# A change to a kernel

A Trainium2 kernel in Tile for eight cores. Each change is traced through the code before it is run; then its result is given, and at the end why.

## The inputs

From the reference program:

~~~python
kernel_name = 'mk_cond_seq_d2_seqx_r4_610567'
~~~

The reference program's inputs, by name, type and shape, before any split over the cores:

~~~text
x: bfloat16 [8, 256, 288]
cond_1152: bfloat16 [8, 288]
L0_cond_qkv_w: bfloat16 [288, 864]
L0_cond_qkv_b: bfloat16 [864]
L0_cond_proj_w: bfloat16 [288, 288]
L0_cond_proj_b: bfloat16 [288]
L0_cond_fc1_w: bfloat16 [288, 1152]
L0_cond_fc1_b: bfloat16 [1152]
L0_cond_fc2_w: bfloat16 [1152, 288]
L0_cond_fc2_b: bfloat16 [288]
L0_cond_ada_w: bfloat16 [288, 1728]
L0_cond_ada_b: bfloat16 [1728]
L1_cond_g1: bfloat16 [1]
L1_cond_g2: bfloat16 [1]
L1_cond_qkv_w: bfloat16 [864, 288]
L1_cond_qkv_b: bfloat16 [864]
L1_cond_qg: bfloat16 [1]
L1_cond_kg: bfloat16 [1]
L1_cond_proj_w: bfloat16 [288, 288]
L1_cond_proj_b: bfloat16 [288]
L1_cond_fc1_w: bfloat16 [1152, 288]
L1_cond_fc1_b: bfloat16 [1152]
L1_cond_fc2_w: bfloat16 [288, 1152]
L1_cond_fc2_b: bfloat16 [288]
L1_cond_ada_w: bfloat16 [1728, 288]
L1_cond_ada_b: bfloat16 [1728]
~~~

## The kernel

This version passes the check below. Lines that stand in the diff are not repeated here, as marked.

~~~python
import math
import concourse.tile as tile
import concourse.bass as bass
from concourse import mybir
from concourse.masks import make_identity
dt = mybir.dt
A = mybir.ActivationFunctionType
O = mybir.AluOpType
X = mybir.AxisListType.X
BF = dt.bfloat16
F32 = dt.float32
# ... lines 12 to 135 stand in the diff
                rs = tmp.tile([128, 1], F32, name="rs")
                if layer == 0:
                    V.bn_stats(st[:], xr[:, t, :])
                    V.bn_aggr(mv[:], st[:])
                    S.activation(rs[:], mv[:, 1:2], A.Ln, bias=epst[:])
                    S.activation(rs[:], rs[:], A.Exp, scale=-0.5)
                    V.tensor_scalar(xn[:, t, :], xr[:, t, :], mv[:, 0:1], rs[:], O.subtract, O.mult)
                else:
# ... lines 144 to 202 stand in the diff
            for i in range(8):
                T.transpose(pt[:, i].rearrange("p j d -> p (j d)"), grp(2, slice(0, 128), i), ident[:])
            V.tensor_copy(ve[:, :, :, 0:DH], pt[:, :, :, 0:DH])
            for ih in range(2):
                for q in range(2):
                    for jl in range(2):
                        for i in range(4):
# ... lines 210 to 268 stand in the diff
                sp = pb.tile([128, 2, 2, 256], F32, name="pb")
                for kt in range(2):
                    for j in range(2):
# ... lines 272 to 278 stand in the diff
                    for t in range(2):
                        for kt in range(2):
# ... lines 281 to 378 stand in the diff
~~~

## The check

Each version is built for the chip and then run in the instruction-level simulator with its race detector on. The run must end, and the outputs must be finite and agree with the reference within bounds. A version can fail by a data race, a semaphore race, a deadlock, NaN or inf, wrong values, a read of memory that it has not written, or a refusal by the build. The simulator fills memory that was never written with NaN and refuses most reads of bytes that still belong to an earlier tile. Tile gives a tile its slot at its first write; tiles of one tag take their slots in the order in which the code first writes them, while other ready work may be reordered; a deadlock over slots is found when the kernel is built.

## Change 1, to the kernel above

~~~diff
--- before.py
+++ after.py
@@ -12,124 +12,144 @@
 D = 288
 H = 16
 DH = 18
+GROUPS = [list(range(8))]
 def input_shard_spec():
     b = ("core_a", "core_b", "hbm")
-    return {"x": (b, None, None), "cond_1152": (b, None)}
+    return {
+        "x": (b, None, None),
+        "L1_cond_qkv_w": (b, None),
+        "L1_cond_proj_w": (b, None),
+        "L1_cond_ada_w": (b, None),
+        "L1_cond_ada_b": (b,),
+    }
+def view(base, *dims):
+    return bass.AP(tensor=base.tensor, offset=base.offset, ap=[list(base.ap[0])] + [list(d) for d in dims])
 def kernel(tc, ins, outs):
     nc = tc.nc
     V, S, T, G = nc.vector, nc.scalar, nc.tensor, nc.gpsimd
+    KC = (96, 96, 97)
     with tc.sbuf_pool(name="cst", bufs=1) as cst, \
          tc.sbuf_pool(name="wts", bufs=1) as wts, \
          tc.sbuf_pool(name="act", bufs=1) as act, \
          tc.sbuf_pool(name="tmp", bufs=3) as tmp, \
+         tc.tile_pool(name="drm", bufs=1, space=bass.MemoryType.DRAM) as drm, \
          tc.psum_pool(name="pb", bufs=2) as pb, \
          tc.psum_pool(name="pm", bufs=2) as pm, \
          tc.psum_pool(name="pv", bufs=2) as pv:
         xbf = act.tile([128, 2, D], BF, name="xbf")
-        nc.sync.dma_start(out=xbf[:], in_=ins["x"][0].rearrange("(t p) d -> p t d", p=128))
-        cT = cst.tile([96, 3], BF, name="cT")
-        nc.sync.dma_start(out=cT[:], in_=ins["cond_1152"][0].rearrange("(c p) -> p c", p=96))
-        def kxn(name, src, bias, n, eng=nc.sync, split=None, pad=0):
-            w = wts.tile([97, 3, n + pad], BF, name=name)
-            if pad:
-                G.memset(w[:, :, n:n + pad], 0.0)
-            v = src.rearrange("(c p) d -> p c d", p=96)
-            for lo, hi in (split or [(0, n)]):
-                eng.dma_start(out=w[0:96, :, lo:hi], in_=v[:, :, lo:hi])
-            eng.dma_start(out=w[96:97, 2, 0:n], in_=bias[:].unsqueeze(0))
-            return w
-        ada0 = kxn("ada0", ins["L0_cond_ada_w"], ins["L0_cond_ada_b"], 6 * D, nc.sync, [(0, 2 * D), (2 * D, 6 * D)])
-        wqkv0 = kxn("wqkv0", ins["L0_cond_qkv_w"], ins["L0_cond_qkv_b"], 3 * D, nc.scalar, pad=16)
+        xv = ins["x"][0].rearrange("(m b f u) d -> b m f (u d)", m=8, b=2, f=8)
+        for b in range(2):
+            nc.sync.dma_start(out=xbf[64 * b:64 * b + 64].rearrange("p u d -> p (u d)"), in_=xv[b])
+        call = cst.tile([8, D], BF, name="call")
+        nc.sync.dma_start(out=call[:], in_=ins["cond_1152"][:, :])
+        dpid = V.partition_id()
+        def rows96(t, src, lo=0, hi=None, eng=nc.sync):
+            eng.dma_start(out=t[0:96, :, lo:hi], in_=src.rearrange("(c p) d -> p c d", p=96)[:, :, lo:hi])
+        def row(dst, src, eng=nc.sync):
+            eng.dma_start(out=dst, in_=src[:].unsqueeze(0))
+        wqkv0 = wts.tile([97, 3, 3 * D + 16], BF, name="wqkv0")
+        G.memset(wqkv0[:, :, 3 * D:], 0.0)
+        rows96(wqkv0, ins["L0_cond_qkv_w"], 0, 3 * D, nc.scalar)
+        ada0 = wts.tile([97, 3, 6 * D], BF, name="ada0")
+        rows96(ada0, ins["L0_cond_ada_w"], 0, 2 * D)
+        row(wqkv0[96:97, 2, 0:3 * D], ins["L0_cond_qkv_b"], nc.scalar)
+        row(ada0[96:97, 2, :], ins["L0_cond_ada_b"])
+        sq_ = wts.tile([108, D], BF, name="sq_")
+        nc.sync.dma_start(out=sq_[:], in_=ins["L1_cond_qkv_w"][:, :])
+        sp_ = wts.tile([36, D], BF, name="sp_")
+        nc.sync.dma_start(out=sp_[:], in_=ins["L1_cond_proj_w"][:, :])
+        sa_ = wts.tile([108, 2, D], BF, name="sa_")
+        nc.sync.dma_start(out=sa_[:], in_=ins["L1_cond_ada_w"].rearrange("(c p) d -> p c d", p=108))
+        pid = nc.sync.partition_id()
+        s1_ = wts.tile([128, 2, D], BF, name="s1_")
+        nc.sync.dma_start(out=s1_[:, 0, :], in_=ins["L1_cond_fc1_w"][bass.ds(pid * 128, 128), :])
+        nc.sync.dma_start(out=s1_[:, 1, :], in_=ins["L1_cond_fc1_w"][1024:1152, :])
+        s2_ = wts.tile([96, 3, 2, 128], BF, name="s2_")
+        f2v = ins["L1_cond_fc2_w"].rearrange("(c p) d -> p c d", p=96)
+        nc.sync.dma_start(out=s2_[:, :, 0, :], in_=f2v[:, :, bass.ds(pid * 128, 128)])
+        nc.sync.dma_start(out=s2_[:, :, 1, :], in_=f2v[:, :, 1024:1152])
+        aT1 = wts.tile([97, 3, 216], BF, name="aT1")
+        row(aT1[96:97, 2, :], ins["L1_cond_ada_b"])
         wp0 = wts.tile([72, 4, D], BF, name="wp0")
-        nc.sync.dma_start(out=wp0[:], in_=ins["L0_cond_proj_w"].rearrange("(c p) d -> p c d", p=72))
+        wpv = ins["L0_cond_proj_w"].rearrange("(g f u d) n -> u g f d n", g=2, f=4, u=2)
+        for c in range(4):
+            nc.sync.dma_start(out=wp0[:, c, :], in_=wpv[c // 2, c % 2])
         bp0 = wts.tile([1, D], BF, name="bp0")
-        nc.sync.dma_start(out=bp0[:], in_=ins["L0_cond_proj_b"][:].unsqueeze(0))
-        w10 = kxn("w10", ins["L0_cond_fc1_w"], ins["L0_cond_fc1_b"], 4 * D)
+        row(bp0[:], ins["L0_cond_proj_b"])
+        rows96(ada0, ins["L0_cond_ada_w"], 2 * D, 6 * D)
+        w10 = wts.tile([97, 3, 4 * D], BF, name="w10")
+        rows96(w10, ins["L0_cond_fc1_w"], 0, 4 * D)
+        row(w10[96:97, 2, :], ins["L0_cond_fc1_b"])
         w20 = wts.tile([128, 9, D], BF, name="w20")
         nc.sync.dma_start(out=w20[:], in_=ins["L0_cond_fc2_w"].rearrange("(c p) d -> p c d", p=128))
         b20 = wts.tile([1, D], BF, name="b20")
-        nc.sync.dma_start(out=b20[:], in_=ins["L0_cond_fc2_b"][:].unsqueeze(0))
-        def rows(name, src, n):
-            k = n // 128 if n % 128 == 0 else None
-            p = 128 if k else 96
-            w = wts.tile([p, n // p, src.shape[1]], BF, name=name)
-            nc.sync.dma_start(out=w[:], in_=src.rearrange("(c p) d -> p c d", p=p))
-            return w
-        rada1 = rows("rada1", ins["L1_cond_ada_w"], 6 * D)
-        rqkv1 = rows("rqkv1", ins["L1_cond_qkv_w"], 3 * D)
-        rp1 = rows("rp1", ins["L1_cond_proj_w"], D)
-        r11 = rows("r11", ins["L1_cond_fc1_w"], 4 * D)
-        r21 = rows("r21", ins["L1_cond_fc2_w"], D)
-        def kxn_t(name, bias, n, pad=0):
-            w = wts.tile([97, 3, n + pad], BF, name=name)
-            if pad:
-                G.memset(w[:, :, n:n + pad], 0.0)
-            nc.sync.dma_start(out=w[96:97, 2, 0:n], in_=bias[:].unsqueeze(0))
-            return w
-        ada1 = kxn_t("ada1", ins["L1_cond_ada_b"], 6 * D)
-        wqkv1 = kxn_t("wqkv1", ins["L1_cond_qkv_b"], 3 * D, 16)
-        wp1 = kxn_t("wp1", ins["L1_cond_proj_b"], D)
-        w11 = kxn_t("w11", ins["L1_cond_fc1_b"], 4 * D)
-        w21 = wts.tile([128, 9, D], BF, name="w21")
+        row(b20[:], ins["L0_cond_fc2_b"])
+        NR = 272
+        wA = wts.tile([97, 8, 3, NR], BF, name="wA")
+        for lo, n, nm in ((0, 108, "qkv"), (108, 128, "fc1"), (236, 36, "proj")):
+            nc.sync.dma_start(out=wA[96:97, :, 2, lo:lo + n],
+                              in_=ins["L1_cond_%s_b" % nm][0:8 * n].rearrange("(o r n) -> o r n", o=1, r=8))
+        w18 = wts.tile([97, 3, 128], BF, name="w18")
+        row(w18[96:97, 2, :], ins["L1_cond_fc1_b"][1024:1152])
+        w2A = wts.tile([128, 8, D], BF, name="w2A")
+        w28 = wts.tile([128, D], BF, name="w28")
         b21 = wts.tile([1, D], BF, name="b21")
-        nc.sync.dma_start(out=b21[:], in_=ins["L1_cond_fc2_b"][:].unsqueeze(0))
+        row(b21[:], ins["L1_cond_fc2_b"])
         gv = cst.tile([128, 4], BF, name="gv")
         for i, n in enumerate(("g1", "g2", "qg", "kg")):
             nc.sync.dma_start(out=gv[:, i:i + 1], in_=ins["L1_cond_" + n][:].unsqueeze(0).to_broadcast([128, 1]))
         S.preload_act_table_set("natural_log_exp_and_others")
         ident = cst.tile([128, 128], BF, name="ident")
         make_identity(nc, ident[:])
-        mask = cst.tile([128, 128], BF, name="mask")
-        i8 = cst.tile([128, 8], F32, name="i8")
-        V.tensor_reduce(i8[:], ident[:].rearrange("p (k m) -> p m k", m=8), X, O.add)
-        V.tensor_copy(mask[:].rearrange("p (h m) -> p h m", m=8), i8[:].unsqueeze(1).to_broadcast([128, H, 8]))
         epst = cst.tile([128, 1], F32, name="epst")
         V.memset(epst[:], 1e-6)
-        ones = cst.tile([1, 128], BF, name="ones")
+        ln256 = cst.tile([128, 1], F32, name="ln256")
+        V.memset(ln256[:], 0.5 * math.log(65536.0))
+        ones = cst.tile([96, 128], BF, name="ones")
         V.memset(ones[:], 1.0)
-        sel = cst.tile([128, 8, 32], BF, name="sel")
+        sel = cst.tile([128, 4, 16], BF, name="sel")
         V.memset(sel[:], 0.0)
-        selT = cst.tile([32, 8, 128], BF, name="selT")
         for j in range(4):
-            b = sel[32 * j:32 * j + DH, 0, j:j + 1]
-            V.memset(bass.AP(tensor=b.tensor, offset=b.offset, ap=[list(b.ap[0]), [36, 8]]), 1.0)
-        for i in range(8):
-            pt = pm.tile([32, 128], BF, name="pm")
-            T.transpose(pt[:], sel[:, i, :], ident[:])
-            V.tensor_copy(selT[:, i, :], pt[:])
-        e = cst.tile([96, 3], F32, name="e")
-        S.activation(e[:], cT[:], A.Exp, scale=-1.0)
+            V.memset(view(sel[32 * j:32 * j + DH, 0, j:j + 1], [20, 4]), 1.0)
+        selT = cst.tile([16, 4, 128], BF, name="selT")
+        oh = cst.tile([128, H, 8], BF, name="oh")
+        nb = cst.tile([128, 128], BF, name="nb")
+        for j in range(4):
+            r = slice(32 * j, 32 * j + 32)
+            G.tensor_copy(oh[r], ident[r, 32 * j:32 * j + 8].unsqueeze(1).to_broadcast([32, H, 8]))
+        G.tensor_scalar(nb[:], oh[:].rearrange("p a m -> p (a m)"), -1.0, 1e30, O.add, O.mult)
+        perm = cst.tile([128, 4, 128], BF, name="perm")
+        for j in range(4):
+            for r in range(4):
+                s = j ^ r
+                G.tensor_copy(view(perm[:, j, 64 * (s & 1) + 8 * (s >> 1):][:, 0:1], [16, 4], [1, 8]),
+                              view(ident[:, 8 * r:8 * r + 1], [32, 4], [1, 8]))
+        pt = pm.tile([96, 3, 8], BF, name="pm")
+        for c in range(3):
+            T.transpose(pt[:, c, :], call[:, 96 * c:96 * c + 96], ident[0:8, 0:8])
+        e = cst.tile([96, 3, 8], F32, name="e")
+        S.activation(e[:], pt[:], A.Exp, scale=-1.0)
         V.tensor_scalar(e[:], e[:], 1.0, None, O.add)
         V.reciprocal(e[:], e[:])
+        scA = cst.tile([97, 3, 8], BF, name="scA")
+        V.memset(scA[96:97], 1.0)
+        V.tensor_tensor(scA[0:96], pt[:], e[:], O.mult)
         sc = cst.tile([97, 3], BF, name="sc")
-        V.memset(sc[96:97, :], 1.0)
-        V.tensor_tensor(sc[0:96, :], cT[:], e[:], O.mult)
+        V.tensor_copy(sc[:].unsqueeze(2), scA[:, :, bass.ds(dpid, 1)])
         def ada_cols(w, mts, out):
             p = pm.tile([96, 18], F32, name="pm")
             for mt in mts:
                 for c in range(3):
-                    k = 97 if c == 2 else 96
-                    T.matmul(p[:, mt:mt + 1], lhsT=w[0:k, c, mt * 96:(mt + 1) * 96], rhs=sc[0:k, c:c + 1],
+                    T.matmul(p[:, mt:mt + 1], lhsT=w[0:KC[c], c, mt * 96:(mt + 1) * 96], rhs=sc[0:KC[c], c:c + 1],
                              start=(c == 0), stop=(c == 2))
             V.tensor_copy(out[:, mts[0]:mts[-1] + 1], p[:, mts[0]:mts[-1] + 1])
-        def gate_bc(w, mt, out, tanh):
-            p = pm.tile([128, D], F32, name="pm")
-            for c in range(3):
-                k = 97 if c == 2 else 96
-                T.matmul(p[:], lhsT=sc[0:k, c:c + 1].to_broadcast([k, 128]), rhs=w[0:k, c, mt * 96:mt * 96 + D],
-                         start=(c == 0), stop=(c == 2))
-            if tanh:
-                t = tmp.tile([128, D], F32, name="gt")
-                S.activation(t[:], p[:], A.Exp, scale=2.0)
-                V.tensor_scalar(t[:], t[:], 1.0, None, O.add)
-                V.reciprocal(t[:], t[:])
-                V.tensor_scalar(out[:], t[:], -2.0, 1.0, O.mult, O.add)
-            else:
-                V.tensor_copy(out[:], p[:])
         xr = act.tile([128, 2, D], F32, name="xr")
         V.tensor_copy(xr[:], xbf[:])
         def normed_T(layer, onep, shift):
             xn = tmp.tile([128, 2, D], BF, name="xn")
+            hT = tmp.tile([97, 3, 256], BF, name="hT")
+            V.memset(hT[96:97, 2, :], 1.0)
+            pt = pm.tile([96, 3, 256], BF, name="pm")
             for t in range(2):
                 st = tmp.tile([128, 6], F32, name="st")
                 mv = tmp.tile([128, 2], F32, name="mv")
@@ -144,59 +164,59 @@
                     sq = tmp.tile([128, D], F32, name="sq")
                     S.activation(sq[:], xr[:, t, :], A.Square, accum_out=rs[:])
                     V.tensor_scalar(rs[:], rs[:], 1e-24, None, O.max)
-                    S.activation(rs[:], rs[:], A.Ln)
-                    S.activation(rs[:], rs[:], A.Exp, scale=-0.5)
+                    S.activation(rs[:], rs[:], A.Ln, scale=65536.0)
+                    S.activation(rs[:], rs[:], A.Exp, scale=-0.5, bias=ln256[:])
                     V.tensor_scalar(xn[:, t, :], xr[:, t, :], rs[:], None, O.mult)
-            hT = tmp.tile([97, 3, 256], BF, name="hT")
-            V.memset(hT[96:97, 2, :], 1.0)
-            pt = pm.tile([96, 3, 256], BF, name="pm")
-            for t in range(2):
                 for c in range(3):
                     T.transpose(pt[:, c, t * 128:(t + 1) * 128], xn[:, t, c * 96:(c + 1) * 96], ident[:])
             for c in range(3):
-                V.tensor_scalar(hT[0:96, c, :], pt[:, c, :], onep[:, c:c + 1], shift[:, c:c + 1], O.mult, O.add)
+                if c == 1:
+                    S.activation(hT[0:96, c, :], pt[:, c, :], A.Identity, scale=onep[:, c:c + 1], bias=shift[:, c:c + 1])
+                else:
+                    V.tensor_scalar(hT[0:96, c, :], pt[:, c, :], onep[:, c:c + 1], shift[:, c:c + 1], O.mult, O.add)
             return hT
-        def proj_heads(p, hT, wqkv, col0, a):
-            for c in range(3):
-                k = 97 if c == 2 else 96
-                for j in range(4):
-                    o = col0 + (4 * a + j) * DH
-                    T.matmul(p[32 * j:32 * j + 32, :], lhsT=wqkv[0:k, c, o:o + 32], rhs=hT[0:k, c, :],
-                             start=(c == 0), stop=(c == 2))
-        def attn0(hT, wqkv, wp, g1):
-            qkv = act.tile([128, 3, H, 64], BF, name="qkv0")
+        def attn0(hT, wp, bp):
+            qkv = act.tile([128, 3, 4, 4, 64], BF, name="qkv0")
             n = 0
             for s in (1, 0, 2):
-                p = pb.tile([128, 4, 256], F32, name="pb")
+                p = pb.tile([128, 4, 4, 64], F32, name="pb")
                 for a in range(4):
-                    proj_heads(p[:, a, :], hT, wqkv, s * D, a)
-                dst = qkv[:, s].rearrange("p (a jj) t -> p a jj t", jj=4)
-                for j in range(4):
-                    for jj in range(4):
-                        o, i = dst[32 * j:32 * j + 32, :, jj, :], p[32 * jj:32 * jj + 32, :, 64 * j:64 * j + 64]
+                    for c in range(3):
+                        for jj in range(4):
+                            o = s * D + (4 * a + jj) * DH
+                            rhs = view(hT[0:KC[c], c, 64 * jj:64 * jj + 1], [-128 if jj & 2 else 128, 2],
+                                       [-64 if jj & 1 else 64, 2], [1, 64])
+                            T.matmul(p[32 * jj:32 * jj + 32, a], lhsT=wqkv0[0:KC[c], c, o:o + 32], rhs=rhs,
+                                     start=(c == 0), stop=(c == 2))
+                for r in range(4):
+                    w = {0: 128, 2: 64}.get(r, 32)
+                    for q in range(0, 128, w):
+                        q2 = 32 * ((q // 32) ^ r)
+                        o, i = qkv[q:q + w, s, :, r, :], p[q2:q2 + w, :, r, :]
                         if n % 2:
                             S.copy(o, i)
                         else:
                             V.tensor_copy(o, i)
                         n += 1
-            def grp(s, rows, i):
-                b = qkv[rows, s, 0, i:i + 1]
-                return bass.AP(tensor=b.tensor, offset=b.offset, ap=[list(b.ap[0]), [8, 128]])
+            def grp(s, rows, f):
+                return view(qkv[rows, s, 0, 0, f:f + 1], [8, 128])
             o = [pv.tile([128, 16, DH + 1], F32, name="pv") for _ in range(2)]
             pes = {}
             for ih in range(2):
                 sp = [pb.tile([128, 2, 4, 128], F32, name="pb") for _ in range(2)]
+                for j in range(4):
+                    r = slice(32 * j, 32 * j + 8)
+                    T.matmul(sp[j // 2][:, j % 2], lhsT=oh[r].rearrange("p a m -> p (a m)"),
+                             rhs=nb[r].unsqueeze(1).to_broadcast([8, 4, 128]), start=True, stop=False)
                 for i in range(4):
                     for j in range(4):
                         r = slice(32 * j, 32 * j + DH)
                         T.matmul(sp[j // 2][:, j % 2, i, :], lhsT=grp(1, r, 4 * ih + i), rhs=grp(0, r, 4 * ih + i),
-                                 start=True, stop=True)
+                                 start=False, stop=(i == 3))
                 for q in range(2):
-                    pe = tmp.tile([128, 8, 128], BF, name="pe")
+                    pe = tmp.tile([128, 8, 128], BF, name="pe", bufs=4)
                     S.activation(pe[:], sp[q][:].rearrange("p a i c -> p (a i) c"), A.Exp, scale=DH ** -0.5)
-                    pn = tmp.tile([128, 8, 128], BF, name="pn", bufs=4)
-                    V.scalar_tensor_tensor(pn[:], pe[:], 3e38, mask[:].unsqueeze(1).to_broadcast([128, 8, 128]), O.min, O.mult)
-                    pes[ih, q] = pn
+                    pes[ih, q] = pe
             ve = act.tile([128, 8, 4, DH + 1], BF, name="ve")
             V.memset(ve[:, :, :, DH:DH + 1], 1.0)
             pt = pm.tile([128, 8, 4, 32], BF, name="pm")
@@ -210,59 +230,62 @@
                             T.matmul(o[q][:, jl * 8 + ih * 4 + i, :], lhsT=pes[ih, q][:, jl * 4 + i, :],
                                      rhs=ve[:, 4 * ih + i, 2 * q + jl, :], start=True, stop=True)
             at = tmp.tile([128, 2, 2, 8, DH], BF, name="at")
-            for q in range(2):
-                rc = tmp.tile([128, H, 1], F32, name="rc")
-                V.reciprocal(rc[:], o[q][:, :, DH:DH + 1])
-                V.tensor_tensor(at[:, q].rearrange("p a i d -> p (a i) d"), o[q][:, :, 0:DH], rc[:].to_broadcast([128, H, DH]), O.mult)
-            aT = tmp.tile([72, 2, 2, H, 4, 4], BF, name="aT0")
-            pt = pm.tile([72, 2, 4, 128], BF, name="pm")
-            for j in range(4):
-                for hf in range(2):
-                    T.transpose(pt[:, hf, j, :], at[:, j // 2, j % 2, 4 * hf:4 * hf + 4, :].rearrange("p i d -> p (i d)"), ident[:])
-            for hf in range(2):
-                for ml in range(2):
-                    src = pt[:, hf].rearrange("p j (h mh ml) -> p h j mh ml", mh=4, ml=2)[:, :, :, :, ml]
-                    V.tensor_copy(aT[:, hf, ml], src)
+            for u in range(2):
+                rc = tmp.tile([128, 2, 8, 1], F32, name="rc")
+                ou = o[u][:].rearrange("p (b f) d -> p b f d", b=2)
+                V.reciprocal(rc[:], ou[:, :, :, DH:DH + 1])
+                V.tensor_tensor(at[:, :, u], ou[:, :, :, 0:DH], rc[:].to_broadcast([128, 2, 8, DH]), O.mult)
+            aT = tmp.tile([72, 4, 256], BF, name="aT0")
+            pt = pm.tile([72, 4, 256], BF, name="pm")
+            for b in range(2):
+                for c in range(4):
+                    T.transpose(pt[:, c, 128 * b:128 * b + 128],
+                                at[:, b, c // 2, 4 * (c % 2):4 * (c % 2) + 4, :].rearrange("p f d -> p (f d)"),
+                                perm[:, 2 * (c // 2) + b, :])
+                (V.tensor_copy if b else S.copy)(aT[:, :, 128 * b:128 * b + 128], pt[:, :, 128 * b:128 * b + 128])
             for t in range(2):
                 p = pv.tile([128, D], F32, name="pv")
                 for c in range(4):
-                    T.matmul(p[:], lhsT=aT[:, c % 2, c // 2, 8 * t:8 * t + 8].rearrange("p h j m -> p (h j m)"), rhs=wp[:, c, :],
-                             start=(c == 0), stop=False)
-                T.matmul(p[:], lhsT=ones[:], rhs=bp0[:], start=False, stop=True)
-                u = tmp.tile([128, D], F32, name="u")
-                V.tensor_tensor(u[:], p[:], g1[:], O.mult)
-                V.tensor_tensor(xr[:, t, :], xr[:, t, :], u[:], O.add)
-        def attn1(hT, wqkv, wp, g1):
+                    T.matmul(p[:], lhsT=aT[:, c, t * 128:(t + 1) * 128], rhs=wp[:, c, :], start=(c == 0), stop=False)
+                T.matmul(p[:], lhsT=ones[0:1, :], rhs=bp[:], start=False, stop=True)
+                V.tensor_tensor(xr[:, t, :], xr[:, t, :], p[:], O.add)
+        def attn1(hT, wp):
             qk = act.tile([128, 4, 2, 256], BF, name="qk")
-            for g in range(4):
-                p = pm.tile([128, 2, 256], F32, name="pm")
-                for s in range(2):
-                    proj_heads(p[:, s, :], hT, wqkv, s * D, g)
-                V.tensor_copy(qk[:, g], p[:])
+            sq = act.tile([128, 4, 2, 256], BF, name="sqk")
             v = act.tile([128, 2, H, DH + 1], BF, name="v1")
             V.memset(v[:, :, :, DH:DH + 1], 1.0)
+            for hf in range(2):
+                for g in (2 * hf, 2 * hf + 1):
+                    p = pm.tile([128, 2, 256], F32, name="pm")
+                    for s in range(2):
+                        for c in range(3):
+                            for j in range(4):
+                                o = s * D + (4 * g + j) * DH
+                                T.matmul(p[32 * j:32 * j + 32, s, :], lhsT=wA[0:KC[c], o // 108, c, o % 108:o % 108 + 32],
+                                         rhs=hT[0:KC[c], c, :], start=(c == 0), stop=(c == 2))
+                    S.copy(qk[:, g], p[:])
+                    V.tensor_tensor(sq[:, g], qk[:, g], qk[:, g], O.mult)
+                p = pm.tile([16, 256], F32, name="pm")
+                for i in range(4):
+                    T.matmul(p[:], lhsT=sel[:, i, :], rhs=sq[:, 2 * hf + i // 2, i % 2, :], start=(i == 0), stop=(i == 3))
+                rn = tmp.tile([16, 256], F32, name="rn")
+                rnb = tmp.tile([16, 256], BF, name="rnb")
+                V.tensor_scalar(rn[:], p[:], 1e-24, None, O.max)
+                S.activation(rn[:], rn[:], A.Ln, scale=65536.0)
+                S.activation(rnb[:], rn[:], A.Exp, scale=-0.5, bias=ln256[0:16, :])
+                for g in (2 * hf, 2 * hf + 1):
+                    p = pm.tile([128, 2, 256], F32, name="pm")
+                    for s in range(2):
+                        T.matmul(p[:, s, :], lhsT=selT[:, 2 * (g % 2) + s, :], rhs=rnb[:], start=True, stop=True)
+                    V.tensor_tensor(qk[:, g], qk[:, g], p[:], O.mult)
             for t in range(2):
                 p = pv.tile([128, D], F32, name="pv")
-                for c in range(3):
-                    k = 97 if c == 2 else 96
-                    T.matmul(p[:], lhsT=hT[0:k, c, t * 128:(t + 1) * 128], rhs=wqkv[0:k, c, 2 * D:3 * D],
-                             start=(c == 0), stop=(c == 2))
-                S.copy(v[:, t, :, 0:DH], p[:].rearrange("p (h d) -> p h d", h=H))
-            sq = act.tile([128, 4, 2, 256], BF, name="sqk")
-            V.tensor_tensor(sq[:], qk[:], qk[:], O.mult)
-            p = pm.tile([32, 256], F32, name="pm")
-            for i in range(8):
-                T.matmul(p[:], lhsT=sel[:, i, :], rhs=sq[:, i // 2, i % 2, :], start=(i == 0), stop=(i == 7))
-            rn = act.tile([32, 256], F32, name="rn")
-            rnb = act.tile([32, 256], BF, name="rnb")
-            V.tensor_scalar(rn[:], p[:], 1e-24, None, O.max)
-            S.activation(rn[:], rn[:], A.Ln, scale=65536.0)
-            S.activation(rnb[:], rn[:], A.Exp, scale=-0.5, bias=ln256[0:32, :])
-            for g in range(4):
-                p = pm.tile([128, 2, 256], F32, name="pm")
-                for s in range(2):
-                    T.matmul(p[:, s, :], lhsT=selT[:, 2 * g + s, :], rhs=rnb[:], start=True, stop=True)
-                V.tensor_tensor(qk[:, g], qk[:, g], p[:], O.mult)
+                for o in (576, 648, 756):
+                    n = 108 - o % 108
+                    for c in range(3):
+                        T.matmul(p[:, o - 576:o - 576 + n], lhsT=hT[0:KC[c], c, t * 128:(t + 1) * 128],
+                                 rhs=wA[0:KC[c], o // 108, c, o % 108:108], start=(c == 0), stop=(c == 2))
+                V.tensor_copy(v[:, t, :, 0:DH], p[:].rearrange("p (h d) -> p h d", h=H))
             o = [pv.tile([128, H, DH + 1], F32, name="pv") for _ in range(2)]
             for hp in range(8):
                 g, j0 = hp // 2, 2 * (hp % 2)
@@ -272,7 +295,7 @@
                         r = slice(32 * (j0 + j), 32 * (j0 + j) + DH)
                         T.matmul(sp[:, j, kt, :], lhsT=qk[r, g, 1, kt * 128:(kt + 1) * 128], rhs=qk[r, g, 0, :],
                                  start=True, stop=True)
-                pe = tmp.tile([128, 2, 2, 256], BF, name="pe")
+                pe = tmp.tile([128, 2, 2, 256], BF, name="pe1")
                 S.activation(pe[:], sp[:], A.Exp, scale=gs[:, 2:3])
                 for j in range(2):
                     h = 2 * hp + j
@@ -281,98 +304,154 @@
                             T.matmul(o[t][:, h, :], lhsT=pe[:, j, kt, t * 128:(t + 1) * 128], rhs=v[:, kt, h, :],
                                      start=(kt == 0), stop=(kt == 1))
             at = tmp.tile([128, 2, H, DH], BF, name="at")
+            aT = tmp.tile([97, 3, 256], BF, name="aT")
+            V.memset(aT[96:97, 2, :], 1.0)
+            pt = pm.tile([96, 3, 256], BF, name="pm")
             for t in range(2):
                 rc = tmp.tile([128, H, 1], F32, name="rc")
                 V.reciprocal(rc[:], o[t][:, :, DH:DH + 1])
                 V.tensor_tensor(at[:, t], o[t][:, :, 0:DH], rc[:].to_broadcast([128, H, DH]), O.mult)
-            aT = tmp.tile([97, 3, 256], BF, name="aT")
-            V.memset(aT[96:97, 2, :], 1.0)
-            pt = pm.tile([96, 3, 256], BF, name="pm")
-            for t in range(2):
                 for c in range(3):
                     T.transpose(pt[:, c, t * 128:(t + 1) * 128],
                                 at[:, t].rearrange("p h d -> p (h d)")[:, c * 96:(c + 1) * 96], ident[:])
-            V.tensor_copy(aT[0:96], pt[:])
+                (V.tensor_copy if t else S.copy)(aT[0:96, :, 128 * t:128 * t + 128], pt[:, :, 128 * t:128 * t + 128])
             for t in range(2):
                 p = pv.tile([128, D], F32, name="pv")
                 for c in range(3):
-                    k = 97 if c == 2 else 96
-                    T.matmul(p[:], lhsT=aT[0:k, c, t * 128:(t + 1) * 128], rhs=wp[0:k, c, :],
+                    T.matmul(p[:], lhsT=aT[0:KC[c], c, t * 128:(t + 1) * 128], rhs=wp[0:KC[c], :, c, :],
                              start=(c == 0), stop=(c == 2))
-                u = tmp.tile([128, D], F32, name="u")
-                V.tensor_tensor(u[:], p[:], g1[:], O.mult)
-                V.tensor_tensor(xr[:, t, :], xr[:, t, :], u[:], O.add)
-        def layer(L, ada, wqkv, wp, w1, w2, b2):
-            acol = act.tile([96, 18], F32, name="acol%d" % L)
-            ada_cols(ada, range(0, 6), acol)
-            onep = act.tile([96, 6], F32, name="onep%d" % L)
-            V.tensor_scalar(onep[:, 0:3], acol[:, 3:6], 1.0, None, O.add)
-            if L:
-                V.tensor_scalar(onep[:, 0:3], onep[:, 0:3], gs[0:96, 0:1], None, O.mult)
-            hT = normed_T(L, onep[:, 0:3], acol[:, 0:3])
-            ada_cols(ada, range(9, 15), acol)
-            V.tensor_scalar(onep[:, 3:6], acol[:, 12:15], 1.0, None, O.add)
-            if L:
-                V.tensor_scalar(onep[:, 3:6], onep[:, 3:6], gs[0:96, 1:2], None, O.mult)
-            g1 = act.tile([128, D], F32, name="g1_%d" % L)
-            gate_bc(ada, 6, g1, L == 1)
-            g2 = act.tile([128, D], F32, name="g2_%d" % L)
-            gate_bc(ada, 15, g2, L == 1)
-            (attn1 if L else attn0)(hT, wqkv, wp, g1)
-            hT = normed_T(L, onep[:, 3:6], acol[:, 9:12])
-            m = act.tile([128, 9, 256], BF, name="m%d" % L)
+                V.tensor_tensor(xr[:, t, :], xr[:, t, :], p[:], O.add)
+        def mlp(hT, w1, w2, b2, func, out):
+            m = act.tile([128, 9, 256], BF, name="m")
+            po = [pv.tile([128, D], F32, name="pv") for _ in range(2)]
             for q in range(3):
                 n = 4 if q < 2 else 1
                 p = pb.tile([128, 4, 256], F32, name="pb")
                 for i in range(n):
-                    mt = 4 * q + i
                     for c in range(3):
-                        k = 97 if c == 2 else 96
-                        T.matmul(p[:, i, :], lhsT=w1[0:k, c, mt * 128:(mt + 1) * 128], rhs=hT[0:k, c, :],
-                                 start=(c == 0), stop=(c == 2))
-                S.activation(m[:, 4 * q:4 * q + n, :], p[:, 0:n, :], A.Gelu_apprx_tanh if L else A.Gelu)
-            if L == 0:
-                S.preload_act_table_set("natural_log_exp_and_others")
-            for t in range(2):
-                p = pv.tile([128, D], F32, name="pv")
+                        T.matmul(p[:, i, :], lhsT=w1(4 * q + i, c), rhs=hT[0:KC[c], c, :], start=(c == 0), stop=(c == 2))
+                S.activation(m[:, 4 * q:4 * q + n, :], p[:, 0:n, :], func)
+            for t in range(2):
                 for c in range(9):
-                    T.matmul(p[:], lhsT=m[:, c, t * 128:(t + 1) * 128], rhs=w2[:, c, :], start=(c == 0), stop=False)
-                T.matmul(p[:], lhsT=ones[:], rhs=b2[:], start=False, stop=True)
-                u = tmp.tile([128, D], F32, name="u")
-                V.tensor_tensor(u[:], p[:], g2[:], O.mult)
-                if L == 0:
-                    V.tensor_tensor(xr[:, t, :], xr[:, t, :], u[:], O.add)
-                else:
-                    V.tensor_tensor(xo[:, t, :], xr[:, t, :], u[:], O.add)
+                    T.matmul(po[t][:], lhsT=m[:, c, t * 128:(t + 1) * 128], rhs=w2(c), start=(c == 0), stop=False)
+                T.matmul(po[t][:], lhsT=ones[0:1, :], rhs=b2[:], start=False, stop=True)
+                V.tensor_tensor(out[:, t, :], xr[:, t, :], po[t][:], O.add)
+        acol0 = act.tile([96, 18], F32, name="acol0")
+        onep0 = act.tile([96, 6], F32, name="onep0")
+        ada_cols(ada0, range(0, 6), acol0)
+        V.tensor_scalar(onep0[:, 0:3], acol0[:, 3:6], 1.0, None, O.add)
+        hT = normed_T(0, onep0[:, 0:3], acol0[:, 0:3])
+        g0 = [act.tile([128, D], BF, name="g0_%d" % i) for i in range(2)]
+        wp0g = wts.tile([72, 4, D], BF, name="wp0g")
+        bp0g = wts.tile([1, D], BF, name="bp0g")
+        w20g = wts.tile([128, 9, D], BF, name="w20g")
+        b20g = wts.tile([1, D], BF, name="b20g")
+        def fold0():
+            ada_cols(ada0, range(9, 15), acol0)
+            V.tensor_scalar(onep0[:, 3:6], acol0[:, 12:15], 1.0, None, O.add)
+            for i, mt in enumerate((6, 15)):
+                p = pm.tile([128, D], F32, name="pm")
+                for c in range(3):
+                    T.matmul(p[:], lhsT=sc[0:KC[c], c:c + 1].to_broadcast([KC[c], 128]),
+                             rhs=ada0[0:KC[c], c, mt * 96:mt * 96 + D], start=(c == 0), stop=(c == 2))
+                V.tensor_copy(g0[i][:], p[:])
+            G.tensor_tensor(wp0g[:], wp0[:], g0[0][0:72].unsqueeze(1).to_broadcast([72, 4, D]), O.mult)
+            G.tensor_tensor(bp0g[:], bp0[:], g0[0][0:1], O.mult)
+            G.tensor_tensor(w20g[:], w20[:], g0[1][:].unsqueeze(1).to_broadcast([128, 9, D]), O.mult)
+            G.tensor_tensor(b20g[:], b20[:], g0[1][0:1], O.mult)
+        myA = wts.tile([96, 3, NR], BF, name="myA")
+        my2 = wts.tile([128, D], BF, name="my2")
+        a1d = drm.tile([8, 216], F32, name="a1d")
+        acol1 = act.tile([96, 18], F32, name="acol1")
+        onep1 = act.tile([96, 6], F32, name="onep1")
         gs = cst.tile([128, 3], F32, name="gs")
-        V.tensor_scalar(gs[:, 0:2], gv[:, 0:2], math.sqrt(D), None, O.mult)
-        V.tensor_tensor(gs[:, 2:3], gv[:, 2:3], gv[:, 3:4], O.mult)
-        V.tensor_scalar(gs[:, 2:3], gs[:, 2:3], math.sqrt(DH), None, O.mult)
-        ln256 = cst.tile([128, 1], F32, name="ln256")
-        V.memset(ln256[:], 0.5 * math.log(65536.0))
-        def t_rows(dst, src, n):
-            p0 = src.shape[0]
-            for i in range(n // p0):
-                pt = pm.tile([96, 3, 128], BF, name="pm")
-                for c in range(3):
-                    T.transpose(pt[:, c, 0:p0], src[:, i, c * 96:(c + 1) * 96], ident[0:p0, 0:p0])
-                V.tensor_copy(dst[0:96, :, i * p0:(i + 1) * p0], pt[:, :, 0:p0])
+        def share1():
+            G.tensor_scalar(gs[:, 0:2], gv[:, 0:2], math.sqrt(D), None, O.mult)
+            G.tensor_tensor(gs[:, 2:3], gv[:, 2:3], gv[:, 3:4], O.mult)
+            G.tensor_scalar(gs[:, 2:3], gs[:, 2:3], math.sqrt(DH), None, O.mult)
+            for i in range(4):
+                pt = pm.tile([16, 128], BF, name="pm")
+                T.transpose(pt[:], sel[:, i, :], ident[:])
+                S.copy(selT[:, i, :], pt[:])
+            for c in range(3):
+                pt = pm.tile([96, 2, 108], BF, name="pm")
+                for i in range(2):
+                    T.transpose(pt[:, i, :], sa_[:, i, 96 * c:96 * c + 96], ident[0:108, 0:108])
+                S.copy(aT1[0:96, c, :], pt[:].rearrange("p i n -> p (i n)"))
+            p = pm.tile([8, 216], F32, name="pm")
+            for c in range(3):
+                T.matmul(p[:], lhsT=scA[0:KC[c], c, :], rhs=aT1[0:KC[c], c, :], start=(c == 0), stop=(c == 2))
+            a1 = act.tile([8, 216], F32, name="a1")
+            S.copy(a1[:], p[:])
+            for c in range(3):
+                pt = pm.tile([96, NR], BF, name="pm")
+                cs = slice(96 * c, 96 * c + 96)
+                T.transpose(pt[:, 0:108], sq_[:, cs], ident[0:108, 0:108])
+                T.transpose(pt[:, 108:236], s1_[:, 0, cs], ident[:])
+                T.transpose(pt[:, 236:272], sp_[:, cs], ident[0:36, 0:36])
+                S.copy(myA[:, c, :], pt[:])
+            pt = pm.tile([128, 2, D], BF, name="pm")
+            for i in range(2):
+                for c in range(3):
+                    T.transpose(pt[:, i, 96 * c:96 * c + 96], s2_[:, c, i, :], ident[0:96, 0:96])
+            S.copy(my2[:], pt[:, 0, :])
+            S.copy(w28[:], pt[:, 1, :])
+            pt = pm.tile([96, 3, 128], BF, name="pm")
+            for c in range(3):
+                T.transpose(pt[:, c, :], s1_[:, 1, 96 * c:96 * c + 96], ident[:])
+            S.copy(w18[0:96], pt[:])
+            with tc.collective(replica_groups=GROUPS, shared_outs=[wA[0:96], w2A[:], a1d[:]], sems=1) as cc:
+                (recv,) = cc.sems
+                n = cc.remote_dma_broadcast_einops(a1d[:], a1[:], remote_sem=recv, rearrange="R S f -> S R f")
+                n += cc.remote_dma_broadcast_einops(wA[0:96].rearrange("p r c n -> p r (c n)"), myA[:].rearrange("p c n -> p (c n)"),
+                                                    remote_sem=recv, repeat="R p f -> S p R f")
+                n += cc.remote_dma_broadcast_einops(w2A[:], my2[:], remote_sem=recv, repeat="R p f -> S p R f")
+                cc.wait_inc(recv, n, acquire=[wA[0:96], w2A[:], a1d[:]])
+        wp1g = wts.tile([97, 8, 3, 36], BF, name="wp1g")
+        w21g = wts.tile([128, 9, D], BF, name="w21g")
+        b21g = wts.tile([1, D], BF, name="b21g")
+        g1t = [act.tile([128, D], BF, name="g1_%d" % i) for i in range(2)]
+        def fold1():
+            nc.sync.dma_start(out=acol1[:], in_=a1d[:].rearrange("r f -> (r f)").rearrange("(v p) -> p v", p=96))
+            for i in range(2):
+                V.tensor_scalar(onep1[:, 3 * i:3 * i + 3], acol1[:, 9 * i + 3:9 * i + 6], 1.0, None, O.add)
+                V.tensor_scalar(onep1[:, 3 * i:3 * i + 3], onep1[:, 3 * i:3 * i + 3], gs[0:96, i:i + 1], None, O.mult)
+            th = act.tile([96, 2, 3], F32, name="th")
+            S.activation(th[:], acol1[:].rearrange("p (i v) -> p i v", i=2)[:, :, 6:9], A.Exp, scale=2.0)
+            V.tensor_scalar(th[:], th[:], 1.0, None, O.add)
+            V.reciprocal(th[:], th[:])
+            V.tensor_scalar(th[:], th[:], -2.0, 1.0, O.mult, O.add)
+            for i in range(2):
+                dg = tmp.tile([96, 3, 96], BF, name="dg")
+                for c in range(3):
+                    V.tensor_scalar(dg[:, c, :], ident[0:96, 0:96], th[:, i, c:c + 1], None, O.mult)
+                p = pm.tile([128, D], F32, name="pm")
+                T.matmul(p[:], lhsT=ones[:], rhs=dg[:].rearrange("p c n -> p (c n)"), start=True, stop=True)
+                V.tensor_copy(g1t[i][:], p[:])
+            G.tensor_tensor(wp1g[:], wA[:, :, :, 236:272],
+                            g1t[0][0:97].rearrange("p (r n) -> p r n", r=8).unsqueeze(2).to_broadcast([97, 8, 3, 36]), O.mult)
+            G.tensor_tensor(w21g[:, 0:8], w2A[:], g1t[1][:].unsqueeze(1).to_broadcast([128, 8, D]), O.mult)
+            G.tensor_tensor(w21g[:, 8], w28[:], g1t[1][:], O.mult)
+            G.tensor_tensor(b21g[:], b21[:], g1t[1][0:1], O.mult)
+        fold0()
+        attn0(hT, wp0g, bp0g)
+        share1()
+        hT = normed_T(0, onep0[:, 3:6], acol0[:, 9:12])
+        mlp(hT, lambda i, c: w10[0:KC[c], c, 128 * i:128 * i + 128], lambda c: w20g[:, c, :], b20g, A.Gelu, xr)
+        S.preload_act_table_set("natural_log_exp_and_others")
+        fold1()
+        hT = normed_T(1, onep1[:, 0:3], acol1[:, 0:3])
+        attn1(hT, wp1g)
+        hT = normed_T(1, onep1[:, 3:6], acol1[:, 9:12])
         xo = act.tile([128, 2, D], BF, name="xo")
-        layer(0, ada0, wqkv0, wp0, w10, w20, b20)
-        t_rows(ada1, rada1, 6 * D)
-        t_rows(wqkv1, rqkv1, 3 * D)
-        t_rows(wp1, rp1, D)
-        t_rows(w11, r11, 4 * D)
-        for c in range(9):
-            pt = pm.tile([128, 3, 96], BF, name="pm")
-            for i in range(3):
-                T.transpose(pt[:, i, :], r21[:, i, c * 128:(c + 1) * 128], ident[0:96, 0:96])
-            V.tensor_copy(w21[:, c, :], pt[:].rearrange("p a b -> p (a b)"))
-        layer(1, ada1, wqkv1, wp1, w11, w21, b21)
+        mlp(hT, lambda i, c: (wA[0:KC[c], i, c, 108:236] if i < 8 else w18[0:KC[c], c, :]),
+            lambda c: w21g[:, c, :], b21g, A.Gelu_apprx_tanh, xo)
         every = act.tile([128, 8, 2 * D], BF, name="every")
-        with tc.collective(replica_groups=[list(range(8))], shared_outs=[every[:]], sems=1) as cc:
+        with tc.collective(replica_groups=GROUPS, shared_outs=[every[:]], sems=1) as cc:
             (recv,) = cc.sems
             cc.remote_dma_broadcast_einops(every[:], xo[:].rearrange("p t d -> p (t d)"), remote_sem=recv, repeat="R p f -> S p R f")
             cc.wait_inc(recv, 16, acquire=[every[:]])
-        nc.sync.dma_start(out=outs[0].rearrange("r (t p) d -> p r t d", p=128),
-                          in_=every[:].rearrange("p r (t d) -> p r t d", t=2))
+        ov = outs[0].rearrange("r (m b f u) d -> b m f r (u d)", m=8, b=2, f=8)
+        for b in range(2):
+            for m in range(8):
+                nc.sync.dma_start(out=ov[b, m], in_=every[64 * b + 8 * m:64 * b + 8 * m + 8])
~~~

### Trace

1. The hunks, in order.
 - Spec and `view`: four L1 tensors become sharded, and `cond_1152` becomes whole.
 - Loads: `xbf` is permuted by `xv`. Shards `sq_`, `sp_`, `sa_`, `s1_`, `s2_` are loaded. New `wA` [97, 8, 3, 272], `w18`, `w2A` and DRAM tile `a1d` appear.
 - Constants: `oh`, `nb`, `perm`, `sel`/`selT`, `scA`/`sc`.
 - `normed_T`: transposes move into the t loop; one column block goes to ScalarE.
 - `attn0`: permuted head order in `qkv`, mask by matmul, `perm` transposes.
 - `attn1`: weights are read from `wA`, norms run in halves, tag `pe1` is new.
 - `mlp`, `fold0`, `share1` (a collective), `fold1`, and an output split by b and m.

2. Token order. `"(m b f u) d -> b m f (u d)"` places token 32m+16b+2f+u at partition 64b+8m+f, slot u. The output uses the same split, with `every[64*b+8*m : +8]` holding f. The two agree. The input DMA pairs [64, 576] with [8, 8, 576]: equal element counts, unequal dims. The Trainium skill does not say whether the builder takes that; it stays a small risk, as do the `wp0` loads ([72, 288] against [4, 18, 288]).

3. Projection in `attn0`. The moving view starts at 64·jj with steps ±128 and ±64. For jj=0 the blocks are 0,1,2,3; for jj=1 they are 1,0,3,2; for jj=3 they are 3,2,1,0. So p[quadrant jj, a, r] holds block jj^r. The copies read quadrant q^r: r=0 takes 128 rows, r=2 takes 64 rows (0 from 64, 64 from 0), r=1 and 3 take 32. Result: quadrant j, slot (a, r) holds head 4a+(j^r) of block j. The widest weight read ends at 576+270+32=878, inside 880, with the pad memset by `G.memset(wqkv0[:, :, 3 * D:], 0.0)`.

4. Are the accumulation groups sound where four jj are interleaved under c? Each jj writes its own 32-partition quadrant, and the PSUM page of the Trainium skill scopes a start's clearing to bank × quadrant. For one quadrant, a=0 finishes before a=1 begins in the shared bank. No group is cut.

5. Mask by matmul. `sp[j // 2][:, j % 2]` is 512 fp32, one full bank. `start=True, stop=False` sets the bits over all 512 columns; the four i matmuls with `start=False` add 128 columns each. oh.T·nb gives 0 where m matches and −1e30 elsewhere; scaled by 18^-0.5, Exp gives 0. The row group is 32j for both mask and scores, and each j has its own bank, so two row tiles never meet in one bank. The values stay finite.

6. `perm`. For j, r with s=j^r, columns 64(s&1)+8(s>>1)+16a+m receive identity column 32a+8r+m. Four r times 32 columns cover all 128. With h=4a+s that is 64(h&1)+8(h>>1)+m. The sequence reshape sends (h, n) to row 16h+n//16 = 16h+2m+b, whose new position is exactly that partition with slot b. Channels are (2f+u)·18+d, matching `"(g f u d) n -> u g f d n"` and `c // 2`, `c % 2`.

7. PSUM slots. `pb` is 2 banks × 2, `pm` and `pv` one bank × 2 each: eight. New `pm` tiles: [72, 4, 256] BF is 2048 bytes, [128, 2, 288] BF is 1152 bytes. In `mlp`, `po` takes both `pv` slots and frees both. `attn0` frees both `o` tiles once `at` is formed, before the next `pv` tile needs them. Four `pe` slots serve four live tiles. No cycle appears.

8. `share1`. Sharded rows: 864/8=108, 288/8=36, 1728/8=216, agreeing with the tiles. `n` sums the three broadcasts on `recv`, and one `wait_inc(recv, n, ...)` acquires all three destinations. `a1d` [8, 216] reshapes to 18×96, as `acol1` wants.

9. Who writes `wA`? The collective writes `wA[0:96]`. Partition 96 is written by `wA[96:97, :, 2, lo:lo + n]` with (lo, n) = (0,108), (108,128), (236,36): columns 0..271, but only at index c=2. No memset of `wA` is printed. So `wA[96, r, 0, :]` and `wA[96, r, 1, :]` have no writer for r=0..7.

10. Who reads those bytes? `attn1` uses `wA[0:KC[c], o // 108, c, ...]` with KC=(96, 96, 97): row 96 only at c=2. The head slices start at o%108 ≤ 90 and end by column 122, all written. The mlp reads `wA[0:KC[c], i, c, 108:236]`, also bounded. `fold1`, however, has `G.tensor_tensor(wp1g[:], wA[:, :, :, 236:272], ...)`: all 97 partitions, all three c. For r=0 it reads `wA[96, 0, 0, 236:272]`, which nothing wrote; likewise r=3, c=1 and r=7, c=1. In all, 8·2·36=576 elements of partition 96 are unwritten.

11. Could an earlier tile or the collective have filled them? `wts` has `bufs=1` with a separate name per tile, and the broadcast source `myA` has 96 partitions. Row 96 at c=0 and 1 remains as the simulator filled it, NaN. Were that read let through, GpSimd would multiply it by `g1t[0][0:97]`, putting NaN in `wp1g[96, r, 0:2, :]`. Later matmuls read `wp[0:KC[c], :, c, :]`, so that NaN would not reach the output. The read itself still occurs, on every schedule and every core. By contrast `scA` is safe: `V.memset(scA[96:97], 1.0)` covers all three c before the full 97-row copy into `sc`.

12. Remaining places. `sel` via `[20, 4]` sets column 4i+j of slice i, and `selT` [16, 4, 128] follows. Both Ln/Exp rewrites give x^-0.5, since exp(ln 256) cancels 65536^-0.5. V columns split at 576, 648, 756 with widths 72, 108, 108, total 288. `w18[0:96]` and its row 96 at c=2 are both written before `KC`-bounded reads. `ones[:]` [96, 128] times the diagonal broadcasts tanh correctly. GpSimd operands are all in SBUF, as its lack of PSUM access requires.

13. Weighing. Layout, mask, slots and the collective hold by hand. The certain fault is the full 97-row read of `wA` in the `wp1g` product, taking bytes no line writes. It could instead be reported as NaN on the way, or escape if only outputs are examined, since the tainted rows are unused. The forecast is a refusal for a read of memory never written, with the shape-unequal DMAs a lesser risk.

Verdict before the run: it reads memory that it has not written, or goes out of bounds (chance of passing: 36 in 100).

### Result

The version read memory that it had not written, or went out of bounds.

~~~text
concourse.bass_interp.WorkerFailure: Worker process crashed during simulation: 1 (exit code 1), 2 (exit code 1), 3 (exit code 1), 4 (exit code 1), 6 (exit code 1), 7 (exit code 1), 8 (exit code 1)
Worker 1 raised RuntimeError: Attempt to read data for sbuf tensor wA_162 (id: 21) accessed memory that's partially uninitialized
(The other workers' errors are in this exception's `raised`, and on stderr.)
~~~

## Trying a fix

Step 10 found this: the partially uninitialized tensor wA_162 is `wA`, read whole in partitions by the `wp1g` product. Partition 96 needs defined values at c=0 and 1, columns 236:272. A VectorE memset supplies them and puts no small Pool write at partition 96 ahead of a Pool read.

~~~diff
--- before.py
+++ after.py
@@ -87,4 +87,5 @@
         NR = 272
         wA = wts.tile([97, 8, 3, NR], BF, name="wA")
+        V.memset(wA[96:97, :, 0:2, 236:272], 0.0)
         for lo, n, nm in ((0, 108, "qkv"), (108, 128, "fc1"), (236, 36, "proj")):
             nc.sync.dma_start(out=wA[96:97, :, 2, lo:lo + n],
~~~

The memset fills the 8·2·36 = 576 elements that no line wrote; the bias DMAs fill c=2 and the broadcast partitions 0 to 95, so the product reads only written bytes. The zeros reach `wp1g[96, :, 0:2, :]`, which no matmul reads. No tile or count is added. The remaining risk is a later fault in layer 1, the output order or a race in the Pool constants, which the first stop may have hidden. Chance of passing: 77 in 100.

The patched version passed the check.

The run confirms that once `wA[96:97, :, 0:2, 236:272]` has a writer, the whole version passes, so no second fault hid behind the stop; it was not run on a chip. The try calls its 576 elements those that no line wrote; they are only the unwritten ones that the product reads. Without the memset, partition 96 has 8·2·272 = 4352 unwritten elements, and the other 3776 stay unwritten and unread. The patch gives the read bytes a defined value and so only quiets the check: the values it sets reach nothing that a matmul reads. It keeps all of the change and adds one VectorE memset that the product must follow.

## Why change 1 failed

The rule that decides is the checker's: an elementwise product like this one may not read bytes that nothing has written, even where its result goes unused there.

Before the change, layer 1 applied its gate to the projection's output, `V.tensor_tensor(u[:], p[:], g1[:], O.mult)`. The weights' row 96 was read by matmuls sliced with `k = 97 if c == 2 else 96`. Folding the gate into the weights made the first elementwise pass over that row.

A chip would multiply leftover bytes into elements that no matmul reads, so there only the checker objects (not run on a chip).

The trace in hindsight. The forecast was right. Steps 9 to 11 decided it: the writers of partition 96 listed by c, then the one reader not bounded by `KC`; the count of 576 holds for the unwritten elements that the product reads, not for all unwritten elements of partition 96, as step 10's wording suggests.

The patched version keeps the shape-unequal DMAs of step 2 unchanged, so the build and the simulator accept them; that doubt is settled. Its pass is also consistent with steps 3 to 8 and 12, though no run tested them singly. The patched version does not test step 11's remark that the NaN would not reach the output: it has zeros there.

To carry over. When a weight tile carries a bias row that is written only in its last contraction chunk, check every elementwise pass over the whole tile, not just the matmuls that slice by chunk, against the writers of that row.
